# A change to a kernel

A Trainium2 kernel in raw Bass. Each change is traced through the code before it is run; then its result is given, and at the end why.

## The inputs

From the reference program:

~~~python
kernel_name = 'mk_gnn_resnorm_d2_gnn_r16_b51d02'
~~~

The reference program's inputs, by name, type and shape:

~~~text
x: float32 [6250, 32]
src: int32 [106250]
dst: int32 [106250]
edge_attr_3: float32 [106250, 3]
edge_weight: float32 [106250]
edge_weight1: float32 [106250, 1]
L0_gnn_Wl: float32 [3, 32, 256]
L0_gnn_bl: float32 [3, 256]
L0_gnn_Wr: float32 [3, 32, 256]
L0_gnn_br: float32 [3, 256]
L0_gnn_att: float32 [3, 8, 32]
L0_gnn_conv_bias: float32 [3, 32]
L0_gnn_bn_gamma: float32 [3, 32]
L0_gnn_bn_beta: float32 [3, 32]
L1_gnn_w1: float32 [1, 64]
L1_gnn_b1: float32 [64]
L1_gnn_w2: float32 [64, 384]
L1_gnn_b2: float32 [384]
~~~

## The kernel

This version passes the check below. Parts that the changes do not touch are left out, as marked.

~~~python
# ... lines 1 to 3 stand in the diff
import numpy as np
from concourse import mybir
P = 128
N, C, H, LAYERS, E = 6250, 32, 8, 3, 106250
BLOCKS = -(-N // P)
NB = 4 * -(-BLOCKS // 4)
PAIR = 2 * P
PAIRS = -(-E // PAIR)
ROWS = PAIRS + 1
S6 = 6
BODIES = 8
GS = S6 * BODIES
NBODIES = 2 * -(-(PAIRS + BLOCKS - 1) // (2 * S6))
GROUPS = -(-NBODIES // BODIES)
LASTB = NBODIES - (GROUPS - 1) * BODIES
NS = NBODIES * S6
NSP = -(-NS // P) * P
KQ = NSP // P
J = 3
CH = 16
CW = J * PAIR
C1 = C + 1
HC = H * C
AGG = H * C1 + H
ZW = HC + H
# ... lines 29 to 32 left out
SELF = NB // 2
ZS = SELF + NS
QS = NS // J + SELF
AGGS = NS + GROUPS + 1
NUMBERS = NS + 2
LAG = 3
AHEAD = 8
WIDE = 8 + 8 * 5
ALU = mybir.AluOpType
ACT = mybir.ActivationFunctionType
AX = mybir.AxisListType
# ... lines 44 to 49 stand in the diff
    with ctx:
        def sb(name, shape, dt=F32):
            return ctx.enter_context(nc.sbuf_tensor(name, shape, dt))
        def sem(name):
            return ctx.enter_context(nc.semaphore(name))
# ... lines 55 to 61 left out
        w_rows = dram("w_rows", (1, NSP * PAIR))
        v_edges = dram("v_edges", (P, NSP * 2 * 3))
        xn = sb("xn", [P, NB, C])
        hn = sb("hn", [P, NB, C])
# ... lines 66 to 72 stand in the diff
        ident = sb("ident", [P, P])
        iota_f = sb("iota_f", [P, P])
        iota_p = sb("iota_p", [P, 1])
        mask_c = sb("mask_c", [P, CH])
# ... lines 77 to 82 left out
        atts = sb("atts", [P, LAYERS, HC])
# ... lines 84 to 90 left out
        xs = sb("xs", [P, 2, GS, 2, C1])
        dr = sb("dr", [P, S6, PAIR], BF16)
# ... lines 93 to 101 stand in the diff
        pg = sb("pg", [P, J * 2, CH, H])
        mg = sb("mg", [P, J * 2, CH, H])
        fl = sb("fl", [P, 3 * CW + 1], BF16)
# ... lines 105 to 121 left out
        xp = sb("xp", [P, 2, 2, HC])
# ... lines 123 to 126 left out
        psum = ctx.enter_context(nc.psum_tensor("psum", [P, 8, 512], F32))
        def z_ps(r, lo=0, hi=ZW):
            return psum[:, 2 * r:2 * r + 2, lo:hi]
# ... lines 130 to 178 left out
        bsum2 = in_xs([LAYERS * ZW])
        bhb = in_xs([LAYERS * ZW], BF16)
        srow = in_acc([KQ, PAIR], I32)
# ... lines 182 to 188 stand in the diff
        lastr = px[:].rearrange("p a b c -> p (a b c)")[:, 0:KQ * PAIR].rearrange("p (q e) -> p q e", q=KQ)
# ... lines 190 to 199 left out
        tq = in_l1([3, 6, 24])
# ... lines 201 to 213 stand in the diff
        s_set = sem("s_set")
# ... lines 215 to 225 left out
        gat = [sem(f"gat{s}") for s in range(S6)]
        drl = [sem(f"drl{h}") for h in range(2)]
        front_done = sem("front_done")
        xt_done = sem("xt_done")
        xs_done = sem("xs_done")
        z_done = sem("z_done")
# ... lines 232 to 238 stand in the diff
        px_done = sem("px_done")
        pm_done = sem("pm_done")
        agg_done = sem("agg_done")
        acc_done = sem("acc_done")
# ... lines 243 to 267 left out
        gb_done = sem("gb_done")
# ... lines 269 to 271 left out
        h_done = sem("h_done")
# ... lines 273 to 296 left out
        abs1_done = sem("abs1_done")
# ... lines 298 to 303 stand in the diff
        flat_d = dlocs.rearrange("o (q p e) -> p (o q) e", q=KQ, p=P)
# ... lines 305 to 307 left out
        def _(sp):
            sp.dma_start(dsti, dst.rearrange("r e -> (r e)").rearrange("(p e) -> p e", p=P)).then_inc(s_in, 16)
            sp.dma_start(xn[:, 0:BLOCKS, :], x).then_inc(s_in, 16)
            for k in range(3):
                sp.dma_start(wz[32 * k:32 * k + 32, :, 0:HC], Wr.rearrange("l c k -> c l k")).then_inc(s_wt, 16)
            sp.dma_start(wz[96:128, :, 0:HC], Wl.rearrange("l c k -> c l k")).then_inc(s_wt, 16)
            sp.dma_start(watt, att.rearrange("l h c -> (l h c)").partition_broadcast(P)).then_inc(s_wt, 16)
            sp.dma_start(bsum.rearrange("p (l z) -> p l z", l=LAYERS)[:, :, 0:HC], bl.partition_broadcast(P)).then_inc(s_wt, 16)
            sp.dma_start(bsum2.rearrange("p (l z) -> p l z", l=LAYERS)[0:96, :, 0:HC], br.partition_broadcast(96)).then_inc(s_wt, 16)
# ... lines 317 to 347 left out
            def load_places(l, g, i):
                for half in range(2):
                    n = steps_of(l, g, i, 3 * half)
                    k0 = (g * BODIES + i) * S6 + 3 * half
# ... lines 352 to 376 left out
            with sp.Fori(0, NS // S6) as i:
                for half in range(2):
                    k0 = i * S6 + 3 * half
# ... lines 380 to 386 left out
        def _(pool):
# ... lines 388 to 410 left out
            def attention_body(l, i, starts):
                k0 = i * 2 * S6
                for s in range(2 * S6):
# ... lines 414 to 416 left out
                    for t in range(2):
# ... lines 418 to 421 left out
                        if t == 0 and (s >= LAG or not starts):
                            to = rowsets[:, bass.ds((k0 + (2 * GS + s - LAG)) % (2 * GS), 1), :, 0:C].rearrange("p o q c -> p (o q) c") \
# ... lines 424 to 508 left out
        def _(pe):
# ... lines 510 to 517 left out
            pe.matmul(psum[0:1, 3, 0:NSP], rd[:, 0:1], mask, start=True, stop=True).then_inc(s_pe, 1)
            pe.wait_ge(s_set, FIELDS)
            pe.wait_ge(s_rows2, 16 * 2 * KQ)
            for r in range(2 * KQ):
# ... lines 522 to 526 left out
                for f in range(3):
                    last = pe.transpose(psum[:, 5 + 2 * (r % 2), f * P:f * P + P],
                                        vrow.rearrange("p q (e f) -> p q e f", f=3)[:, q, e, f], ident[:])
                last.then_inc(s_tr, 1)
            pe.sem_inc(front_done, AHEAD)
            pe.sem_inc(z_done, AHEAD)
# ... lines 533 to 551 stand in the diff
                              start=True, stop=False)
# ... lines 553 to 588 stand in the diff
                pe.wait_ge(c_ends, q + 1)
                pe.matmul(psum[0:H, 6, 0:4 * CH], sel_h[:], ends[:].rearrange("p a c -> p (a c)"),
# ... lines 591 to 594 left out
                pe.matmul(psum[:, 7, 0:2 * CH], sel_ht[:], carry[:, :, 0:CH], start=True, stop=True).then_inc(c_bk, 1)
# ... lines 596 to 598 left out
                for j in range(J):
                    for k in range(2):
                        last = pe.transpose(tp_ps(j)[:, k * P:(k + 1) * P], run_f[:, (2 * j + k) * P:(2 * j + k + 1) * P], ident[:])
                    last.then_inc(c_tp, 1)
                if more:
                    early_fronts(l, g + 1, (2,))
# ... lines 605 to 614 stand in the diff
                for e in range(2):
                    last = pe.transpose(xt_ps(r)[:, e * P:(e + 1) * P], xw[:, r, e, :], ident[:])
                last.then_inc(front_done, 1)
            def transposed_sums(l, m, r):
                pe.wait_ge(gb_done, AHEAD + l * SELF + m + 1)
                pe.wait_ge(at_done, AHEAD + l * SELF + m - 1)
                for e in range(2):
                    for j in range(2):
                        last = pe.transpose(psum[:, 2 * r, e * HC + j * P:e * HC + (j + 1) * P], gb[:, r, e, j * P:(j + 1) * P], ident[:])
                last.then_inc(gt_done, 1)
            def layer_output(l, m, r):
                pe.wait_ge(at_done, AHEAD + l * SELF + m + 1)
                pe.wait_ge(h_done, AHEAD + l * SELF + m - 1)
                for e in range(2):
                    for j in range(2):
                        last = pe.matmul(psum[:, 4 + r, e * C:(e + 1) * C], at[:, r, e * HC + j * P:e * HC + (j + 1) * P],
                                         wn[:, bass.ds(l, 1), j, :].rearrange("p o c -> p (o c)"),
                                         start=(j == 0), stop=(j == 1))
                last.then_inc(o_done, 1)
            with pe.Fori(0, LAYERS) as l:
# ... lines 635 to 641 stand in the diff
                    pe_group(l, g, True, True)
                pe_maxima(l, GROUPS - 2, True)
                pe_group(l, GROUPS - 1, True, True, LASTB)
                for i in range(LASTB, BODIES):
                    pe_body(l, GROUPS - 1, i, False, True, True)
                pe_maxima(l, GROUPS - 1, False)
                pe_group(l, GROUPS, False, True, LASTB)
                for r in range(2):
# ... lines 650 to 660 stand in the diff
                        transposed_sums(l, i * 2 + r + 1, 1 - r)
                        layer_output(l, i * 2 + r, r)
                transposed_sums(l, SELF - 1, 1)
                layer_output(l, SELF - 2, 0)
                layer_output(l, SELF - 1, 1)
                for k in range(2):
                    pe.wait_ge(n_sum, 2 * l + k + 1)
                    pe.matmul(psum[:, 6 + k, 0:C], ones[:], hsum[:, k, :], start=True, stop=True).then_inc(n_all, 1)
# ... lines 669 to 671 left out
            def radial(k, r):
# ... lines 673 to 675 left out
                for e in range(2):
                    rows = hid[:, r, e * P:(e + 1) * P]
                    last = pe.matmul(psum[:, 2 * r + e, 0:HC + P], rows, w2e[:], start=True, stop=True)
                last.then_inc(rr_done, 1)
            def sum_messages(k, s, batch):
# ... lines 681 to 691 left out
                for e in range(2):
                    last = pe.matmul(parts[:, :, 8], oh[:, r, e, :], msg[:, s // 3, 2 * (s % 3) + e, 0:C], start=(e == 0), stop=(e == 1))
# ... lines 694 to 711 left out
        def _(act):
            op = nc.scalar
            act.sem_inc(xt_done, AHEAD)
            act.sem_inc(lin_done, AHEAD)
            act.sem_inc(pm_done, AHEAD)
            act.sem_inc(abs_done, AHEAD)
            act.sem_inc(relu_done, AHEAD)
# ... lines 719 to 763 stand in the diff
                for i in range(n, n + more_b):
                    act_body(l, g, i, False, b, False, i == n + more_b - 1)
# ... lines 766 to 773 stand in the diff
                    act.wait_ge(c_sub, q * J + j + 1)
                    op.activation(pg[:, 2 * j:2 * j + 2], lg[:, 2 * j:2 * j + 2], ACT.Exp).then_inc(c_pg, 1)
                act.wait_ge(c_mg, (q + 1) * J)
            def self_rows(l, m, r):
                act.wait_ge(front_done, AHEAD + l * ZS + NS + m - 1)
                pair = bass.ds(m * 2, 2) if not isinstance(m, int) else slice(m * 2, m * 2 + 2)
                op.copy(xw[:, r, :, 0:C], xn[:, pair, :])
                op.copy(xw[:, r, :, 96:128], xn[:, pair, :]).then_inc(xw_done, 1)
            def self_keep(l, m, r):
                act.wait_ge(front_done, AHEAD + l * ZS + NS + m + 1)
                act.wait_ge(z_done, AHEAD + l * ZS + NS + m - 1)
# ... lines 785 to 792 stand in the diff
                    act_group(l, g, True, True)
                act_maxima(l, GROUPS - 2, True)
                act_group(l, GROUPS - 1, True, True, LASTB, BODIES - LASTB)
# ... lines 796 to 799 left out
                with act.Fori(0, SELF // 2 - 1) as i:
                    for r in range(2):
                        self_keep(l, i * 2 + r, r)
# ... lines 803 to 813 stand in the diff
                    for r in range(2):
                        m = l * SELF + i * 2 + r
                        act.wait_ge(gt_done, AHEAD + m + 1)
                        act.wait_ge(o_done, AHEAD + m - 1)
                        op.copy(at[:, r, 0:2 * HC], psum[:, 2 * r, 0:2 * HC]).then_inc(at_done, 1)
                act.wait_ge(n_var, l + 1)
                op.activation(hsum[:, 2, :], hsum[:, 2, :], ACT.Sqrt).then_inc(n_sqrt, 1)
            for counter in (hid_done, oh1_done, abs1_done, fq_done):
                act.sem_inc(counter, AHEAD)
# ... lines 823 to 831 left out
            def one_hot1(k, r):
                act.wait_ge(ag1_done, AHEAD + k - 1)
                act.wait_ge(oh1_done, AHEAD + k)
                for e in range(2):
                    last = op.activation(dist[:, e, :], iota_f[:], ACT.Abs, bias=ndloc[:, bass.ds(k, 1), e])
# ... lines 837 to 867 left out
        def _(v):
# ... lines 869 to 872 left out
            op.memset(ones[:], 1.0)
# ... lines 874 to 879 stand in the diff
            op.tensor_scalar(ident[:], iota_f[:], iota_p[:, 0:1], None, ALU.is_equal)
# ... lines 881 to 921 left out
            op.tensor_copy(rd[:, 1:2], psum[0:BLOCKS - 1, 1, 1:2])
            seq(op.tensor_copy(col, psum[0:BLOCKS - 1, 1, 0:2]))
            seq(op.tensor_scalar(mask, iota_k[0:BLOCKS - 1], col[:, 0:1], None, ALU.is_ge))
# ... lines 925 to 931 stand in the diff
            seq(op.tensor_copy(tci, tcol))
# ... lines 933 to 1006 left out
            op.memset(slope[:, 2:3], 1.0)
# ... lines 1008 to 1111 stand in the diff
                v.wait_ge(fl_done, 16 * q + 16)
                op.tensor_scalar(ends[:, 2, :], mask_c[:], open_f[:, CW - 1:CW], None, ALU.mult)
# ... lines 1114 to 1117 left out
            def maxima(l, g, more):
# ... lines 1119 to 1135 left out
                op.tensor_scalar(fhot[:], iota_f[0:H, :], first[:, bass.ds(g, 1)], None, ALU.is_equal)
                v.wait_ge(c_bk, q + 1)
                seq(op.tensor_tensor(back[:], psum[:, 7, 0:2 * CH].rearrange("p (a c) -> p a c", a=2),
# ... lines 1139 to 1145 stand in the diff
                seq(op.tensor_tensor(fix[:, 1:2], carried[0:H, 0:1], run_f[0:H, 0:1], ALU.subtract))
# ... lines 1147 to 1150 left out
                for j in range(J):
                    v.wait_ge(c_tp, q * J + j + 1)
# ... lines 1153 to 1158 left out
                for j in range(J):
                    lasts = laste[:, bass.ds(g * GS, GS), :].rearrange("p (c j) e -> p j e c", j=J)[:, j]
                    op.tensor_tensor(mg[:, 2 * j:2 * j + 2], tp_ps(j).rearrange("p (e c h) -> p e c h", e=2, c=CH),
                                     lasts.unsqueeze(3).to_broadcast([P, 2, CH, H]), ALU.mult).then_inc(c_mg, 1)
# ... lines 1163 to 1183 left out
            def residuals(l, i):
                v.wait_ge(o_done, AHEAD + l * SELF + i * 2 + 2)
                here = hn[:, bass.ds(i * 4, 4), :] if not isinstance(i, int) else hn[:, i * 4:i * 4 + 4, :]
                rows = xn[:, bass.ds(i * 4, 4), :] if not isinstance(i, int) else xn[:, i * 4:i * 4 + 4, :]
# ... lines 1188 to 1191 left out
            with v.Fori(0, LAYERS) as l:
# ... lines 1193 to 1208 left out
                dve_group(l, GROUPS - 1, True, True, LASTB)
                running(l, GROUPS - 1)
                maxima(l, GROUPS - 1, False)
# ... lines 1212 to 1224 stand in the diff
                seq(op.tensor_scalar(g0, den, 0.0, -BIG, ALU.is_equal, ALU.mult))
# ... lines 1226 to 1322 left out
            for counter in (pa_done, pr_done, pb_done, dm_done, dt_done, t_done, q_done, rp_done, msg_done, ad_done):
                v.sem_inc(counter, HELD)
            v.sem_inc(l1_go, 1)
            def prepare(i, half, batch):
                for s in range(3 * half, 3 * half + 3):
                    v.wait_ge(gat[s], 32 * LAYERS * NBODIES + 32 * i + 32)
                f5 = feat[:, 3 * half:3 * half + 3].rearrange("p s e f -> p (s e) f")[:, :, 16:56].rearrange("p n (i v) -> p n i v", i=5)
                unit5 = unit[:, bass.ds(i * S6 + 3 * half, 3)].rearrange("p s e i -> p (s e) i")
                v.wait_ge(dt_done, HELD + batch)
                op.tensor_tensor(tq[:, 0].rearrange("p n (i v) -> p n i v", i=3), f5[:, :, 0:3],
                                 unit5[:, :, 0:3].unsqueeze(3).to_broadcast([P, 6, 3, 8]), ALU.mult).then_inc(dm_done, 1)
            def scalar_product(i, half, batch):
                v.wait_ge(pa_done, HELD + i * S6 + 3 * half - 3)
                v.wait_ge(dm_done, HELD + batch + 1)
# ... lines 1337 to 1346 stand in the diff
                op.tensor_tensor(pa[:, r].rearrange("p e (u t) -> p e u t", t=16),
                                 z_ps(r, 0, 256).rearrange("p e (u t) -> p e u t", t=16),
                                 feat[:, s, :, 0:16].unsqueeze(2).to_broadcast([P, 2, 16, 16]), ALU.mult).then_inc(pa_done, 1)
                if summed is not None:
                    add_messages(summed, b)
                v.wait_ge(q_done, HELD + batch + 1)
                v.wait_ge(fq_done, AHEAD + batch + 1)
                v.wait_ge(ag1_done, AHEAD + k + 1 - S6)
                op.tensor_tensor(
                    pb[:, s].rearrange("p e i (u t) -> p e i u t", t=16),
                    z_ps(r, HC, HC + P).rearrange("p e (u t) -> p e u t", t=16).unsqueeze(2).to_broadcast([P, 2, 3, 8, 16]),
                    gq[:, half, n:n + 2].unsqueeze(3).to_broadcast([P, 2, 3, 8, 16]), ALU.mult).then_inc(pb_done, 1)
                if following is not None:
                    prepare(*following)
                v.wait_ge(pa_done, HELD + k + 1)
                if s % 3 == 0:
                    v.wait_ge(ag1_done, AHEAD + k - 3)
                op.tensor_reduce(msg[:, half, n:n + 2, 24:40], pa[:, r].rearrange("p e (u t) -> p e u t", t=16), AX.X, ALU.add).then_inc(pr_done, 1)
                if following is not None:
                    scalar_product(*following)
                if adds is not None:
                    sum_inputs(adds, (s + 3) % S6)
# ... lines 1369 to 1374 left out
            def sum_inputs(k, s):
                v.wait_ge(ag1_done, AHEAD + k + 1)
                v.wait_ge(ad_done, HELD + k)
                op.tensor_reduce(rp, sums_ps(s % 2), AX.X, ALU.add).then_inc(rp_done, 1)
            def add_messages(k, b):
                v.wait_ge(rp_done, HELD + k + 1)
                sums = acc1[:, bass.ds(b, 1), :].rearrange("p o c -> p (o c)")
                op.tensor_tensor(sums, sums, rp, ALU.add).then_inc(ad_done, 1)
            def two_batches(i, starts):
# ... lines 1384 to 1394 stand in the diff
            for s in range(3):
                products(s, s, 0, following=(0, 1, 1) if s == 2 else None)
            messages(0, 0, 0)
            two_batches(0, True)
# ... lines 1399 to 1410 stand in the diff
                                 acc1[:, :, 0:24].rearrange("p b (i u) -> p b i u", i=3), ALU.add))
# ... lines 1412 to 1437 left out
~~~

## The check

Each version is built for the chip and then run in the instruction-level simulator with its race detector on. The run must end, and the outputs must be finite and agree with the reference within bounds. A version can fail by a data race, a semaphore race, a deadlock, NaN or inf, wrong values, a read of memory that it has not written, or a refusal by the build. The simulator fills memory that was never written with NaN and refuses most reads of bytes that still belong to an earlier tile. The race detector takes semaphore waits and drains, with what follows from them, as order. Queue order serves between TensorE's matmuls and transposes, except in the row-tile case below; on another engine it does not order a compute instruction's write after an earlier compute instruction's read, whatever the distance. It also counts as data races, when nothing orders them, two engines on one PSUM bank and 32-partition quadrant, reads included; two matmuls from different row tiles of one tiling mode into one bank and quadrant; and two Pool instructions in which different Q7 cores both read or both write the same 16 partitions, the cores being counted from each operand's start partition. A wait on an engine's compute instruction covers its earlier compute instructions. Most reads of SBUF or PSUM bytes last written under another tensor's name are refused, padding included.

## Change 1, to the kernel above

~~~diff
--- before.py
+++ after.py
@@ -1,3 +1,4 @@
+import itertools
 from contextlib import ExitStack
 from math import pi, sqrt
 import concourse.bass as bass
@@ -44,6 +45,8 @@
 F32, BF16, I32 = mybir.dt.float32, mybir.dt.bfloat16, mybir.dt.int32
 def steps_of(l, g, i, s):
     return l * NS + (g * BODIES + i) * S6 + s
+def pin(engine, count):
+    return count if isinstance(count, int) else engine.snap(count)
 def gatv2_program(nc, x, src, dst, edge_w, edge_v, Wl, bl, Wr, br, att, conv_bias, gamma, beta,
                   w1, b1, w2, b2, out):
     ctx = ExitStack()
@@ -66,7 +69,7 @@
         x3 = sb("x3", [P, NB, 3 * C], BF16)
         acc = sb("acc", [P, NB, AGG])
         self_l = sb("self_l", [P, NB, H])
-        brow = sb("brow", [1, NSP], I32)
+        brow = sb("brow", [1, (NBODIES + 2) * 8], I32)
         srci = sb("srci", [P, NSP, 2], I32)
         ndloc = sb("ndloc", [P, NSP, 2])
         laste = sb("laste", [P, NSP, 2])
@@ -93,9 +96,8 @@
         oht = sb("oht", [P, S6, PAIR], BF16)
         xt = sb("xt", [P, 2, PAIR])
         dist = sb("dist", [P, 2, P])
-        u = sb("u", [P, 2, 2, HC])
-        lr = sb("lr", [P, 2, J, 2, H])
-        lin = sb("lin", [P, 2, J, 2, H])
+        u = sb("u", [P, 2, 2, H, C1])
+        u_flat = u[:].rearrange("p a b h c -> p (a b h c)")[:, 0:4 * HC]
         oh = sb("oh", [P, 3, 2, P])
         px = sb("px", [P, 3, 2, AGG])
         lg = sb("lg", [P, J * 2, CH, H])
@@ -182,7 +184,7 @@
         drow = in_acc([KQ, PAIR], I32)
         dl = in_xs([KQ, PAIR])
         srcf = in_xs([KQ, PAIR])
-        key = u[:].rearrange("p a b c -> p (a b) c")
+        key = u_flat.rearrange("p (q e) -> p q e", q=KQ)
         kw = gate[:].rearrange("p a b c -> p (a b c)")[:, 0:KQ * (PAIR + 2)].rearrange("p (q e) -> p q e", q=KQ)
         dlb = gate[:].rearrange("p a b c -> p (a b c)")[:, KQ * (PAIR + 2):KQ * (PAIR + 2 + P)].bitcast(BF16).rearrange("p (q e) -> p q e", q=KQ)
         valid = gb[:].rearrange("p a b c -> p (a b c)")[:, 0:KQ * PAIR].rearrange("p (q e) -> p q e", q=KQ)
@@ -201,13 +203,13 @@
         gq = in_l1([2, 6, 3, 16])
         msg = in_l1([2, 6, C + 8])
         stat = in_l1([4, NB])
-        pa = u[:]
+        pa = u_flat.rearrange("p (r e c) -> p r e c", r=2, e=2)
         hid = xt
         w2e = sb("w2e", [P, 384])
         pb = xs[:].rearrange("p a b c d -> p (a b c d)")[:, 0:S6 * 768].rearrange("p (a e i x) -> p a e i x", a=S6, e=2, i=3)
         w2raw = xs[:].rearrange("p a b c d -> p (a b c d)")[0:65, 2048:2048 + 384]
         w1c = sb("w1c", [64, 2])
-        kwins = [t[:].rearrange("p a b c -> p (a b c)")[:, 0:CW + 2] for t in (xp, u)]
+        kwins = [xp[:].rearrange("p a b c -> p (a b c)")[:, 0:CW + 2], u_flat[:, 0:CW + 2]]
         s_in = sem("s_in")
         s_wt = sem("s_wt")
         s_iota = sem("s_iota")
@@ -232,7 +234,6 @@
         u_done = sem("u_done")
         r_done = sem("r_done")
         lin_done = sem("lin_done")
-        l_done = sem("l_done")
         oht_done = sem("oht_done")
         abs_done = sem("abs_done")
         relu_done = sem("relu_done")
@@ -298,6 +299,11 @@
         ag1_done = sem("ag1_done")
         passed = sem("passed")
         s_out = sem("s_out")
+        names = itertools.count()
+        def blocks_from(engine, t, j, n):
+            regs = [engine.alloc_register(f"block{next(names)}") for _ in range(n)]
+            engine.load(regs, brow[0:1, t * 8 + j:t * 8 + j + n] if isinstance(t, int) else brow[0:1, bass.ds(t * 8 + j, n)])
+            return [engine.snap(r, donate=True, min_val=0, max_val=BLOCKS - 1) for r in regs]
         block = ctx.enter_context(nc.Block())
         flat_w = w_rows.rearrange("o (q p e) -> p (o q) e", q=KQ, p=P)
         flat_k = keys[:, 1:1 + NSP * PAIR].rearrange("o (q p e) -> p (o q) e", q=KQ, p=P)
@@ -533,19 +539,19 @@
             pe.sem_inc(agg_done, AHEAD)
             pe.sem_inc(gt_done, AHEAD)
             pe.sem_inc(o_done, AHEAD)
-            def front(l, k, s, t):
+            def front(zk, mk, s, gathered, b):
                 r = s % 2
-                pe.wait_ge(gat[s], 32 * t + 32)
-                pe.wait_ge(xt_done, AHEAD + l * ZS + k - 1)
+                pe.wait_ge(gat[s], gathered + 32)
+                pe.wait_ge(xt_done, AHEAD + zk - 1)
                 for e in range(2):
                     pe.transpose(xt_ps(r)[:, e * P:(e + 1) * P], xg[:, s, e, :], ident[:])
-                b = pe.value_load(brow[0:1, bass.ds(k, 1)], min_val=0, max_val=BLOCKS - 1)
-                pe.wait_ge(oht_done, AHEAD + l * NS + k + 1)
+                pe.wait_ge(oht_done, AHEAD + mk + 1)
                 pe.matmul(xt_ps(r)[0:96, 0:PAIR], x3[:, bass.ds(b, 1), :].rearrange("p o c -> p (o c)"),
                           oht[:, s, :], start=True, stop=True).then_inc(front_done, 1)
-            def zed(l, n, r):
-                pe.wait_ge(xt_done, AHEAD + l * ZS + n + 1)
-                pe.wait_ge(lin_done, AHEAD + l * ZS + n - 1)
+            def zed(l, zn, r):
+                pe.wait_ge(xt_done, AHEAD + zn + 1)
+                pe.wait_ge(u_done, AHEAD + zn - 1)
+                pe.wait_ge(lin_done, AHEAD + zn - 1)
                 for e in range(2):
                     out_z = z_ps(r)[:, e, :]
                     pe.matmul(out_z, xt[:, r, e * P:(e + 1) * P], wz[:, bass.ds(l, 1), :].rearrange("p o z -> p (o z)"),
@@ -553,36 +559,41 @@
                     last = pe.matmul(out_z, ones_b[:], bz[:, bass.ds(l, 1), :].rearrange("p o z -> p (o z)"),
                                      start=False, stop=True)
                 last.then_inc(z_done, 1)
-            def aggregate(l, g, k, s):
+            def aggregate(m, added, s):
                 r = s % 2
-                m = l * NS + k
                 pe.wait_ge(relu_done, AHEAD + m + 1)
+                pe.wait_ge(pm_done, AHEAD + m + 1)
                 pe.wait_ge(px_done, AHEAD + m + 1)
-                pe.wait_ge(pm_done, AHEAD + m + 1)
-                pe.wait_ge(acc_done, AHEAD + l * AGGS + 2 + g + k - 1)
+                pe.wait_ge(acc_done, AHEAD + added + 1)
                 for e in range(2):
                     last = pe.matmul(agg_ps(r), oh[:, s % 3, e, :], px[:, s % 3, e, :], start=(e == 0), stop=(e == 1))
                 last.then_inc(agg_done, 1)
             def pe_body(l, g, i, a, b, ends_group):
                 k0 = (g * BODIES + i) * S6
-                t = l * NBODIES + g * BODIES + i
+                gathered = pin(pe, (l * NBODIES + g * BODIES + i) * 32)
+                z0 = pin(pe, l * ZS + k0)
+                m0 = pin(pe, l * NS + k0)
+                added = pin(pe, l * AGGS + g - 1 + k0 - GS)
+                fronts = min(S6, S6 - 4 if ends_group else S6) if a else 0
+                at_blocks = blocks_from(pe, g * BODIES + i + 1, 0, fronts) if fronts else None
                 for s in range(S6):
-                    if a and (s + 4 < S6 or not ends_group):
-                        front(l, k0 + s + 4, (s + 4) % S6, t + (s + 4) // S6)
+                    if s < fronts:
+                        front(z0 + (s + 4), m0 + (s + 4), (s + 4) % S6, gathered + 32 * ((s + 4) // S6), at_blocks[s])
                     if b:
-                        aggregate(l, g - 1, k0 - GS + s, s)
+                        aggregate(m0 + (s - GS), added + s, s)
                     if a and (s + 2 < S6 or not ends_group):
-                        zed(l, k0 + s + 2, s % 2)
+                        zed(l, z0 + (s + 2), s % 2)
             def pe_group(l, g, a, b, n=BODIES):
                 with pe.Fori(0, n - 1) as i:
                     pe_body(l, g, i, a, b, False)
                 pe_body(l, g, n - 1, a, b, True)
             def early_fronts(l, g, steps):
                 for s in steps:
-                    front(l, g * GS + s, s, l * NBODIES + g * BODIES)
+                    b = blocks_from(pe, g * BODIES, 2 + s, 1)[0]
+                    front(l * ZS + g * GS + s, l * NS + g * GS + s, s, (l * NBODIES + g * BODIES) * 32, b)
             def pe_maxima(l, g, more):
                 q = l * GROUPS + g
-                pe.wait_ge(l_done, AHEAD + l * QS + ((g + 1) * CH if more else NS // J))
+                pe.wait_ge(r_done, AHEAD + l * ZS + ((g + 1) * GS if more else NS))
                 for k in range(2 * J):
                     last = pe.transpose(lt_ps[:, k * P:(k + 1) * P], lg[:, k].rearrange("p c h -> p (c h)"), ident[:])
                 last.then_inc(c_lt, 1)
@@ -605,10 +616,10 @@
                 pe.wait_ge(c_fd, q + 1)
                 pe.matmul(psum[:, 6, 0:H], fhot[:], fixd[:], start=True, stop=True).then_inc(c_fn, 1)
                 if more:
-                    zed(l, (g + 1) * GS, 0)
+                    zed(l, l * ZS + (g + 1) * GS, 0)
                     early_fronts(l, g + 1, (3,))
                     pe.wait_ge(c_mg, (q + 1) * J)
-                    zed(l, (g + 1) * GS + 1, 1)
+                    zed(l, l * ZS + (g + 1) * GS + 1, 1)
             def self_front(l, m, r):
                 pe.wait_ge(xw_done, AHEAD + l * SELF + m + 1)
                 pe.wait_ge(xt_done, AHEAD + l * ZS + NS + m - 1)
@@ -635,7 +646,7 @@
                 pe.wait_ge(x3_new, l + 1)
                 early_fronts(l, 0, (0, 1, 2, 3))
                 for s in range(2):
-                    zed(l, s, s)
+                    zed(l, l * ZS + s, s)
                 pe_group(l, 0, True, False)
                 with pe.Fori(1, GROUPS - 1) as g:
                     pe_maxima(l, g - 1, True)
@@ -650,11 +661,11 @@
                     self_front(l, r, r)
                 with pe.Fori(0, SELF // 2 - 1) as i:
                     for r in range(2):
-                        zed(l, NS + i * 2 + r, r)
+                        zed(l, l * ZS + NS + i * 2 + r, r)
                     for r in range(2):
                         self_front(l, i * 2 + 2 + r, r)
                 for r in range(2):
-                    zed(l, NS + SELF - 2 + r, r)
+                    zed(l, l * ZS + NS + SELF - 2 + r, r)
                 transposed_sums(l, 0, 0)
                 with pe.Fori(0, SELF // 2 - 1) as i:
                     for r in range(2):
@@ -719,45 +730,45 @@
             act.sem_inc(xw_done, AHEAD)
             act.sem_inc(at_done, AHEAD)
             act.wait_ge(s_ready, 2)
-            def one_hot(l, k, r):
-                act.wait_ge(agg_done, AHEAD + l * NS + k - 2)
-                act.wait_ge(relu_done, AHEAD + l * NS + k)
+            def one_hot(m, k, r):
+                act.wait_ge(agg_done, AHEAD + m - 2)
+                act.wait_ge(relu_done, AHEAD + m)
                 for e in range(2):
                     last = op.activation(dist[:, e, :], iota_f[:], ACT.Abs,
                                          bias=ndloc[:, bass.ds(k, 1), e])
                 last.then_inc(abs_done, 1)
-                act.wait_ge(abs_done, AHEAD + l * NS + k + 1)
+                act.wait_ge(abs_done, AHEAD + m + 1)
                 op.activation(oh[:, r], dist[:], ACT.Relu, bias=1.0, scale=-1.0).then_inc(relu_done, 1)
-            def keep(l, g, i, k, s):
+            def keep(zk, s):
                 r = s % 2
-                act.wait_ge(front_done, AHEAD + l * ZS + k + 1)
-                act.wait_ge(z_done, AHEAD + l * ZS + k - 1)
+                act.wait_ge(front_done, AHEAD + zk + 1)
+                act.wait_ge(z_done, AHEAD + zk - 1)
                 op.copy(xt[:, r, :], xt_ps(r)[:, 0:PAIR]).then_inc(xt_done, 1)
-            def linear(l, n, r, q, c, j):
-                if j == 0:
-                    act.wait_ge(l_done, AHEAD + l * QS + q - 1)
-                act.wait_ge(u_done, AHEAD + l * ZS + n + 1)
-                op.copy(lin[:, c, j], z_ps(r, HC, ZW)).then_inc(lin_done, 1)
-            def weights_of(l, g, i, s):
-                k0 = (g * BODIES + i) * S6
+            def linear(zn, r):
+                act.wait_ge(z_done, AHEAD + zn + 1)
+                act.wait_ge(r_done, AHEAD + zn - 1)
+                op.copy(u[:, r, :, :, C], z_ps(r, HC, ZW)).then_inc(lin_done, 1)
+            def weights_of(m, k, i, s):
                 c, j = i * 2 + s // J, s % J
-                one_hot(l, k0 + s, s % 3)
+                one_hot(m, k, s % 3)
                 op.copy(px[:, s % 3, :, H * C1:AGG],
                         mg[:, 2 * j:2 * j + 2, bass.ds(c, 1), :].rearrange("p e o h -> p e (o h)")).then_inc(pm_done, 1)
             def act_body(l, g, i, a, b, ends_group, ends_b=None):
-                k0 = (g * BODIES + i) * S6
+                k0 = pin(act, (g * BODIES + i) * S6)
+                z0 = pin(act, l * ZS + k0)
+                m0 = pin(act, l * NS + k0 - GS)
                 for s in range(S6):
+                    if a:
+                        linear(z0 + s, s % 2)
                     if b and (s + 1 < S6 or not (ends_group if ends_b is None else ends_b)):
-                        weights_of(l, g - 1, i, s + 1)
-                    if a:
-                        linear(l, k0 + s, s % 2, (g * BODIES + i) * 2 + s // J, s // J, s % J)
+                        weights_of(m0 + (s + 1), k0 + (s + 1 - GS), i, s + 1)
                     if a and (s + 3 < S6 or not ends_group):
-                        keep(l, g, i, k0 + s + 3, s + 3)
+                        keep(z0 + (s + 3), s + 3)
             def act_group(l, g, a, b, n=BODIES, more_b=0):
                 if a:
-                    keep(l, g, 0, g * GS + 2, 2)
+                    keep(l * ZS + g * GS + 2, 2)
                 if b:
-                    weights_of(l, g - 1, 0, 0)
+                    weights_of(l * NS + (g - 1) * GS, (g - 1) * GS, 0, 0)
                 with act.Fori(0, n - 1) as i:
                     act_body(l, g, i, a, b, False)
                 act_body(l, g, n - 1, a, b, True, more_b == 0)
@@ -766,8 +777,8 @@
             def act_maxima(l, g, more):
                 q = l * GROUPS + g
                 if more:
-                    keep(l, g + 1, 0, (g + 1) * GS, 0)
-                    keep(l, g + 1, 0, (g + 1) * GS + 1, 1)
+                    keep(l * ZS + (g + 1) * GS, 0)
+                    keep(l * ZS + (g + 1) * GS + 1, 1)
                 act.wait_ge(c_fx, q + 1)
                 op.activation(fix[:, 2:3], fix[:, 1:2], ACT.Exp).then_inc(c_fe, 1)
                 for j in range(J):
@@ -785,8 +796,8 @@
                 op.copy(xt[:, r, :], xt_ps(r)[:, 0:PAIR]).then_inc(xt_done, 1)
             with act.Fori(0, LAYERS) as l:
                 act.wait_ge(x_new, l + 1)
-                keep(l, 0, 0, 0, 0)
-                keep(l, 0, 0, 1, 1)
+                keep(l * ZS, 0)
+                keep(l * ZS + 1, 1)
                 act_group(l, 0, True, False)
                 with act.Fori(1, GROUPS - 1) as g:
                     act_maxima(l, g - 1, True)
@@ -803,11 +814,11 @@
                     for r in range(2):
                         self_rows(l, i * 2 + 2 + r, r)
                     for r in range(2):
-                        linear(l, NS + i * 2 + r, r, NS // J + i * 2 + r, r, 0)
+                        linear(l * ZS + NS + i * 2 + r, r)
                 for r in range(2):
                     self_keep(l, SELF - 2 + r, r)
                 for r in range(2):
-                    linear(l, NS + SELF - 2 + r, r, NS // J + SELF - 2 + r, r, 0)
+                    linear(l * ZS + NS + SELF - 2 + r, r)
                 act.wait_ge(f_exp, l + 1)
                 op.activation(gate[:, 0:2], gate[:, 0:2], ACT.Exp).then_inc(f_gate, 1)
                 with act.Fori(0, SELF // 2) as i:
@@ -874,6 +885,7 @@
             op.memset(ones_b[:], 1.0)
             op.memset(bz[:], 0.0)
             op.memset(zero1[:], -2.0)
+            op.memset(brow[:], 0)
             op.memset(cnt, 0.0)
             op.memset(xn[:, BLOCKS:NB, :], 0.0)
             v.wait_ge(s_iota, 6)
@@ -925,7 +937,9 @@
             v.sem_inc(s_set, 1)
             v.wait_ge(s_pe, 3)
             steps = psum[:, 2, 0:2 * KQ].rearrange("p (q t) -> p q t", t=2)
-            op.tensor_copy(brow[:], psum[0:1, 3, 0:NSP])
+            by_body = brow[:].rearrange("o (t j) -> o t j", j=8)
+            op.tensor_copy(by_body[:, 0, 2:S6], psum[0:1, 3, 0:S6 - 2])
+            op.tensor_copy(by_body[:, 1:NBODIES + 1, 0:S6], psum[0:1, 3, S6 - 2:S6 - 2 + NS].rearrange("o (t j) -> o t j", j=S6))
             op.tensor_scalar(bcol, steps[:, :, 0], float(P), None, ALU.mult)
             seq(op.tensor_tensor(tcol, kcol, steps[:, :, 1], ALU.add))
             seq(op.tensor_scalar(tcol, tcol, float(PAIRS), None, ALU.min))
@@ -1008,104 +1022,81 @@
             op.memset(real[:, BLOCKS - 1:NB], 0.0)
             seq(None)
             op.tensor_scalar(real[:, BLOCKS - 1:BLOCKS], iota_p[:], float(N - (BLOCKS - 1) * P), None, ALU.is_lt)
-            for counter in (u_done, r_done, l_done, oht_done, px_done, acc_done, gb_done, h_done):
+            for counter in (u_done, r_done, oht_done, px_done, acc_done, gb_done, h_done):
                 v.sem_inc(counter, AHEAD)
             v.sem_inc(c_end, 1)
             v.wait_ge(s_flst, 16 * GROUPS)
             seq(None)
             v.sem_inc(s_ready, 1)
-            def one_hot_t(l, g, i, k, s):
-                v.wait_ge(drl[s // 3 % 2], 16 * (l * NBODIES + g * BODIES + i + s // S6) + 16)
-                v.wait_ge(front_done, AHEAD + l * ZS + k + 1 - S6)
+            def one_hot_t(loaded, zk, s):
+                v.wait_ge(drl[s // 3 % 2], loaded + 16 * (s // S6) + 16)
+                v.wait_ge(front_done, AHEAD + zk + 1 - S6)
                 op.tensor_scalar(oht[:, s % S6, :], dr[:, s % S6, :], iota_p[:, 0:1], None, ALU.is_equal).then_inc(oht_done, 1)
-            def weighted(l, n, r):
-                v.wait_ge(z_done, AHEAD + l * ZS + n + 1)
-                v.wait_ge(r_done, AHEAD + l * ZS + n - 1)
+            def weighted(l, zn, r):
+                v.wait_ge(z_done, AHEAD + zn + 1)
+                v.wait_ge(r_done, AHEAD + zn - 1)
                 op.scalar_tensor_tensor(
-                    u[:, r], z_ps(r, 0, HC), 0.0,
-                    atts[:, bass.ds(l, 1), :].to_broadcast([P, 2, HC]), ALU.max, ALU.mult).then_inc(u_done, 1)
-            def over_channels(l, n, r, q, c, j):
-                if j == 0:
-                    v.wait_ge(l_done, AHEAD + l * QS + q - 1)
-                v.wait_ge(u_done, AHEAD + l * ZS + n + 1)
-                op.tensor_reduce(lr[:, c, j], u[:, r].rearrange("p e (h c) -> p e h c", h=H), AX.X, ALU.add).then_inc(r_done, 1)
-            def logits(l, n, c, steps, to):
-                v.wait_ge(r_done, AHEAD + l * ZS + n + 1)
-                v.wait_ge(lin_done, AHEAD + l * ZS + n + 1)
-                op.tensor_tensor(to, lr[:, c, 0:steps].rearrange("p j e h -> p (j e) h"),
-                                 lin[:, c, 0:steps].rearrange("p j e h -> p (j e) h"), ALU.add).then_inc(l_done, 1)
-            def chunk_logits(l, g, i, half):
-                n = ((g * BODIES + i) * 2 + half) * J + J - 1
-                logits(l, n, half, J, lg[:, :, bass.ds(i * 2 + half, 1), :].rearrange("p k o h -> p (k o) h"))
-            def weigh_rows(l, g, i, k, s):
+                    u[:, r, :, :, 0:C], z_ps(r, 0, HC).rearrange("p e (h c) -> p e h c", h=H), 0.0,
+                    atts[:, bass.ds(l, 1), :].rearrange("p o (h c) -> p o h c", h=H).to_broadcast([P, 2, H, C]),
+                    ALU.max, ALU.mult).then_inc(u_done, 1)
+            def over_channels(zn, r, to):
+                v.wait_ge(u_done, AHEAD + zn + 1)
+                v.wait_ge(lin_done, AHEAD + zn + 1)
+                op.tensor_reduce(to, u[:, r], AX.X, ALU.add).then_inc(r_done, 1)
+            def logits_at(c, j):
+                return lg[:, 2 * j:2 * j + 2, bass.ds(c, 1) if not isinstance(c, int) else slice(c, c + 1), :].rearrange("p e o h -> p e (o h)")
+            def weigh_rows(m, ring, i, s):
                 r, c, j = s % 3, i * 2 + s // J, s % J
-                m = l * NS + k
                 v.wait_ge(xs_done, AHEAD + m + 1)
                 v.wait_ge(agg_done, AHEAD + m - 2)
-                rows = xs[:, bass.ds((l * GROUPS + g) % 2, 1), bass.ds(i * S6 + s, 1), :, :].rearrange("p o q e c -> p (o q e) c")
+                rows = xs[:].rearrange("p g s q c -> p (g s) q c")[:, bass.ds(ring + s, 1), :, :].rearrange("p o e c -> p (o e) c")
                 op.tensor_tensor(
                     px[:, r, :, 0:H * C1].rearrange("p e (h c) -> p e h c", h=H),
                     rows.unsqueeze(2).to_broadcast([P, 2, H, C1]),
                     pg[:, 2 * j:2 * j + 2, bass.ds(c, 1), :].rearrange("p e o h -> p e (o h)").unsqueeze(3).to_broadcast([P, 2, H, C1]),
                     ALU.mult).then_inc(px_done, 1)
-            def block_at(k):
-                return v.value_load(brow[0:1, bass.ds(k, 1)], min_val=0, max_val=BLOCKS - 1)
-            def add_sums(l, g, k, r, b):
-                v.wait_ge(agg_done, AHEAD + l * NS + k + 1)
-                v.wait_ge(acc_done, AHEAD + l * AGGS + 2 + g + k)
+            def add_sums(m, added, r, b):
+                v.wait_ge(agg_done, AHEAD + m + 1)
+                v.wait_ge(acc_done, AHEAD + added + 2)
                 sums = acc[:, bass.ds(b, 1), :].rearrange("p o a -> p (o a)")
                 op.tensor_tensor(sums, sums, agg_ps(r), ALU.add).then_inc(acc_done, 1)
             def dve_body(l, g, i, a, b, starts_group, ends_group):
                 k0 = (g * BODIES + i) * S6
-                ahead = None
+                z0 = pin(v, l * ZS + k0) if a else None
+                loaded = pin(v, (l * NBODIES + g * BODIES + i) * 16) if a else None
+                if b:
+                    m0 = pin(v, l * NS + k0 - GS)
+                    added = pin(v, l * AGGS + g - 1 + k0 - GS)
+                    ring = pin(v, (l * GROUPS + g - 1) % 2 * GS + i * S6)
                 for s in range(S6):
-                    r = s % 2
-                    adds = b and (s > 1 or not starts_group)
+                    if a:
+                        weighted(l, z0 + s, s % 2)
                     if b:
-                        weigh_rows(l, g - 1, i, k0 - GS + s, s)
-                    if adds and not a:
-                        add_sums(l, g - 1, k0 - GS + s - 2, r, block_at(k0 - GS + s - 2))
-                    if adds and a and s == 0:
-                        ahead = block_at(k0 - GS - 2)
-                    if a and s == 0:
-                        one_hot_t(l, g, i, k0 + 5, 5)
-                    if a and s == 0 and not starts_group:
-                        chunk_logits(l, g, i - 1, 1)
-                    if adds and a:
-                        add_sums(l, g - 1, k0 - GS + s - 2, r, ahead)
-                    if a and s == J:
-                        chunk_logits(l, g, i, 0)
-                    if a and s > 0 and (s + 5 < S6 or not ends_group):
-                        one_hot_t(l, g, i, k0 + s + 5, s + 5)
+                        weigh_rows(m0 + s, ring, i, s)
+                    if b and s == 0:
+                        at_blocks = blocks_from(v, (g - 1) * BODIES + i, 0, S6)
                     if a:
-                        weighted(l, k0 + s, r)
-                    if b and a and s + 1 < S6 and (s > 0 or not starts_group):
-                        ahead = block_at(k0 - GS + s - 1)
-                    if b and a and ends_group and s + 1 == S6:
-                        ahead = block_at(k0 - GS + s - 1)
-                    if a:
-                        over_channels(l, k0 + s, r, (g * BODIES + i) * 2 + s // J, s // J, s % J)
-                return ahead
+                        over_channels(z0 + s, s % 2, logits_at(i * 2 + s // J, s % J))
+                    if b and (s > 1 or not starts_group):
+                        add_sums(m0 + (s - 2), added + (s - 2), s % 2, at_blocks[s])
+                    if a and (s + 5 < S6 or not ends_group):
+                        one_hot_t(loaded, z0 + (s + 5), s + 5)
             def dve_group(l, g, a, b, n=BODIES):
                 dve_body(l, g, 0, a, b, True, False)
                 with v.Fori(1, n - 1) as i:
                     dve_body(l, g, i, a, b, False, False)
-                ahead = dve_body(l, g, n - 1, a, b, False, True)
-                whole = a and b and n == BODIES
-                if whole:
-                    last = block_at(g * GS - 1)
-                if a:
-                    chunk_logits(l, g, n - 1, 1)
+                dve_body(l, g, n - 1, a, b, False, True)
                 if a and b:
                     for i in range(n, BODIES):
                         dve_body(l, g, i, False, True, False, True)
                 if b:
-                    k = min(g * GS, NS) if isinstance(g, int) else g * GS
-                    add_sums(l, g - 1, k - 2, 0, ahead if whole else block_at(k - 2))
-                    add_sums(l, g - 1, k - 1, 1, last if whole else block_at(k - 1))
+                    t = min(g * BODIES, NBODIES) if isinstance(g, int) else g * BODIES
+                    last = blocks_from(v, t, 0, 2)
+                    for s in range(2):
+                        add_sums(l * NS + t * S6 - 2 + s, l * AGGS + g - 1 + t * S6 - 2 + s, s, last[s])
             def early_places(l, g, steps):
                 for s in steps:
-                    one_hot_t(l, g, 0, g * GS + s, s)
+                    one_hot_t((l * NBODIES + g * BODIES) * 16, l * ZS + g * GS + s, s)
             open_f, open_b = fl[:, CW + 1:2 * CW + 1], fl[:, 2 * CW + 1:3 * CW + 1]
             def running(l, g):
                 q = l * GROUPS + g
@@ -1139,7 +1130,7 @@
                                      mask_c[:].unsqueeze(1).to_broadcast([P, 2, CH]), ALU.mult))
                 seq(op.tensor_reduce(carried[:], back[:], AX.X, ALU.add))
                 op.scalar_tensor_tensor(run_f[:], open_f, carried[:, 0:1], run_f[:], ALU.add, ALU.max)
-                b = v.value_load(brow[0:1, bass.ds(g * GS, 1)], min_val=0, max_val=BLOCKS - 1)
+                b = blocks_from(v, g * BODIES, 2, 1)[0]
                 seq(None)
                 seq(op.scalar_tensor_tensor(run_f[:], open_b, carried[:, 1:2], run_f[:], ALU.add, ALU.max))
                 v.sem_inc(c_t, 1)
@@ -1212,13 +1203,11 @@
                 dve_group(l, GROUPS, False, True, LASTB)
                 with v.Fori(0, SELF // 2) as i:
                     for r in range(2):
-                        weighted(l, NS + i * 2 + r, r)
+                        weighted(l, l * ZS + NS + i * 2 + r, r)
                     for r in range(2):
-                        over_channels(l, NS + i * 2 + r, r, NS // J + i * 2 + r, r, 0)
-                    for r in range(2):
-                        logits(l, NS + i * 2 + r, r, 1, self_l[:, bass.ds(i * 4 + 2 * r, 2), :])
+                        over_channels(l * ZS + NS + i * 2 + r, r, self_l[:, bass.ds(i * 4 + 2 * r, 2), :])
                 v.wait_ge(acc_done, AHEAD + (l + 1) * AGGS)
-                v.wait_ge(l_done, AHEAD + (l + 1) * QS)
+                v.wait_ge(r_done, AHEAD + (l + 1) * ZS)
                 sums = acc[:, :, 0:H * C1].rearrange("p b (h c) -> p b h c", h=H)
                 den, top = sums[:, :, :, C], acc[:, :, H * C1:AGG]
                 g0, g1, g2, g3 = (gate[:, k] for k in range(4))
@@ -1337,10 +1326,11 @@
                 op.tensor_reduce(feat[:, 3 * half:3 * half + 3].rearrange("p s e f -> p (s e) f")[:, :, 0:8],
                                  tq[:, 0].rearrange("p n (i v) -> p n v i", i=3), AX.X, ALU.add).then_inc(dt_done, 1)
             def block_of(k):
-                return v.value_load(brow[0:1, bass.ds(k, 1)], min_val=0, max_val=BLOCKS - 1)
-            def products(k, s, batch, adds=None, summed=None, following=None):
+                t, j = k
+                return blocks_from(v, t, 2 + j if j < S6 - 2 else j - (S6 - 2) + 8, 1)[0]
+            def products(k, s, batch, adds=None, summed=None, following=None, home=None):
                 r, half, n = s % 2, s // 3, 2 * (s % 3)
-                b = block_of(summed) if summed is not None else None
+                b = block_of(home) if summed is not None else None
                 v.wait_ge(rr_done, AHEAD + k + 1)
                 v.wait_ge(dt_done, HELD + batch + 1)
                 v.wait_ge(pr_done, HELD + k - 1)
@@ -1384,11 +1374,11 @@
                 k = i * S6
                 for s in range(3):
                     products(k + 3 + s, 3 + s, 2 * i + 1, k + s, None if starts and s == 0 else k + s - 1,
-                             (i + 1, 0, 2 * i + 2) if s == 2 else None)
+                             (i + 1, 0, 2 * i + 2) if s == 2 else None, (i, s - 1) if s else (i - 1, S6 - 1))
                 messages(k + 3, 1, 2 * i + 1)
                 for s in range(3):
                     products(k + 6 + s, s, 2 * i + 2, k + 3 + s, k + 2 + s,
-                             (i + 1, 1, 2 * i + 3) if s == 2 else None)
+                             (i + 1, 1, 2 * i + 3) if s == 2 else None, (i, 2 + s))
                 messages(k + 6, 0, 2 * i + 2)
             prepare(0, 0, 0)
             scalar_product(0, 0, 0)
@@ -1399,12 +1389,12 @@
             with v.Fori(1, NS // S6 - 1) as i:
                 two_batches(i, False)
             for s in range(3):
-                products(NS - 3 + s, 3 + s, NS // 3 - 1, NS - S6 + s, NS - S6 + s - 1)
+                products(NS - 3 + s, 3 + s, NS // 3 - 1, NS - S6 + s, NS - S6 + s - 1, None, (NBODIES - 1, s - 1) if s else (NBODIES - 2, S6 - 1))
             messages(NS - 3, 1, NS // 3 - 1)
-            add_messages(NS - 4, block_of(NS - 4))
+            add_messages(NS - 4, block_of((NBODIES - 1, 2)))
             for s in range(3):
                 sum_inputs(NS - 3 + s, 3 + s)
-                add_messages(NS - 3 + s, block_of(NS - 3 + s))
+                add_messages(NS - 3 + s, block_of((NBODIES - 1, 3 + s)))
             v.wait_ge(ad_done, HELD + NS)
             seq(op.tensor_tensor(xn[:, :, 0:8], xn[:, :, 0:8], acc1[:, :, 24:32], ALU.add))
             seq(op.tensor_tensor(xn[:, :, 8:C].rearrange("p b (u i) -> p b i u", i=3), xn[:, :, 8:C].rearrange("p b (u i) -> p b i u", i=3),
~~~

### Trace

1. The hunks in order.
- `itertools` is imported, and `pin` snaps loop expressions into values.
- `brow` becomes [1, (NBODIES+2)*8] I32.
- `u` becomes [P,2,2,H,C1]; `lr`, `lin` and `l_done` go; `key`, `pa` and `kwins` view `u_flat`.
- `blocks_from` loads several `brow` entries into fresh registers.
- TensorE: `front`, `zed` and `aggregate` take pinned counts, `zed` also waits on `u_done`, and `pe_maxima` waits on `r_done`.
- ScalarE: `linear` waits on `z_done` and `r_done`, copies PSUM into `u[..., C]`, and moves ahead of `weights_of`.
- VectorE: `brow` gets a memset and two copies; `weighted` writes `u[..., 0:C]`; `over_channels` reduces into `lg` or `self_l`; the body is reordered; `block_of` takes (t, j).

2. Constants. BLOCKS = 49, NB = 52, PAIRS = 416, NBODIES = 2*ceil(464/12) = 78, GROUPS = 10, LASTB = 6, NS = 468, NSP = 512, KQ = 4, SELF = 26, ZS = 494, AGGS = 479. `key` is u_flat, 1024 elements as [4,256], as before. `u` grows by 128 bytes, `brow` by 512; `lr` and `lin` free 768.

3. Layout of `brow`. Row 0, columns 2..5, holds steps 0..3. Rows 1..78, columns 0..5, hold step 4+(t-1)*6+j = 6t-2+j; the source ends at column 472, below NSP.
- TensorE `blocks_from(pe, t+1, 0, fronts)` gives steps 6t+4+s, as `front` needs.
- `early_fronts` column 2+s gives 6t+s.
- `dve_body` row (g-1)*8+i, column s, gives k0-GS+s-2. Row 0, columns 0 and 1, hold memset zeros, unused since `starts_group` skips s<2.
- The tail with t = 78 gives steps 466 and 467.
- `block_of((i,4))` reads 8i+8, step 6i+4. `block_of((i,5))` gives 6i+5. For `starts`, s = 0, `summed` is None and nothing is read.
All indices match the old ones.

4. Is the memset ordered before the copies? Both run on VectorE. `seq(...)` calls stand between them, at `seq(op.tensor_copy(col, ...))` and the `mask` line. The body of `seq` is left out; its use after producers points to a wait or an explicit drain, and either covers earlier instructions. The two copies write disjoint columns. Readers come after `s_ready` or later `seq` calls, as the old `value_load` did.

5. Counts of the pinned waits. In `aggregate`, `added + s + 1` = l*AGGS+g-1+k0-GS+s+1, and the old value was l*AGGS+2+(g-1)+k-1. These are equal. In `add_sums`, `added+(s-2)+2` equals the old 2+(g-1)+k with k = k0-GS+s-2. `gathered + 32*((s+4)//6) + 32` and `loaded` also agree. `pe_maxima` waits for `r_done` at (g+1)*48, or 468 for the last group, which is the last reduce of the group. `ring + s` spans 0..95.

6. Who reads the z banks? `z_ps(r)` is `psum[:, 2r:2r+2, lo:hi]`, all 128 partitions. ZW = 264, so columns 0..255 and 256..263 sit in the same bank for each e.
- VectorE `weighted(zn)` reads `z_ps(r, 0, HC)` after `z_done >= zn+1` and `r_done >= zn-1`.
- ScalarE `linear(zn)` reads `z_ps(r, HC, ZW)` after the same two waits.
The old line `act.wait_ge(u_done, AHEAD + l * ZS + n + 1)` put the ScalarE read after the VectorE read. It is removed.

7. Does another wait restore that order? Take l = 0, g = 0, i = 0, s = 0, r = 0, banks 0 and 1.
- ScalarE has run `keep(0)`, `keep(1)` and `keep(2)`. These wait on `front_done` up to 8+3 and `z_done` up to 8+1.
- Fronts 0..2 wait on gathers, `xt_done` and `oht_done` from `early_places`. All of these precede `weighted(0)` on VectorE.
- `linear(0)` waits on `z_done >= 9` and `r_done >= 7`, the latter met by the AHEAD preload. Nothing there follows `weighted(0)`.
- VectorE `weighted(0)` waits on `z_done >= 9` and `r_done >= 7`, never on `lin_done`. Only the later `over_channels(0)` waits on `lin_done >= 9`.
Both reads are released by the same `z_done` increment, with no order in either direction.

8. A middle trip, s = 3 with b true. ScalarE's last waits are in `weights_of` (`agg_done >= m-2`) and `keep(zk = z0+5)`, which needs front z0+5 and `z_done >= z0+4`. That front needed `one_hot_t` for step z0+5, issued at VectorE s = 0. The `agg_done` wait reaches back to an earlier `weigh_rows`. `r_done >= zn-1` covers `over_channels(zn-2)`. None of these reaches `weighted(z0+3)`, so the gap recurs on every step. The self loop at NS+i*2+r has the same pair of waits.

9. What that overlap means. The Trainium skill, "PSUM — Partial Sum Buffer", states that a ScalarE read and a VectorE read on one bank and quadrant collide even at disjoint columns, raising `PSUM_COLLISION` and returning wrong data. The check counts two engines on one bank and quadrant as a data race, reads included. This pair qualifies at the first `zed` result.

10. Remaining hazards on `u`.
- `weighted` writes columns 0..31 and `linear` writes column 32 of each head; the bytes are disjoint.
- Both wait for `r_done >= zn-1`, the reduce of step zn-2, which last read slot r.
- `over_channels` waits for both writers, so all 33 columns are written before the read.
- `zed(zn)` now waits on both `u_done` and `lin_done` at zn-1, so TensorE's overwrite of the bank is ordered after both readers.

11. Writes to `lg`. `over_channels` of group g+1 overwrites `lg`, which the Exp in `act_maxima` reads. For j = 0 at step 0: `zed` of step 0 follows `c_fd` only, while step 1 follows `c_mg`. The old first `lg` write came at s = 3, after z of step 1. The new first write comes at s = 0. `weigh_rows` at s = 0 precedes it and reads `pg`, and VectorE increments `c_mg` itself. Whether VectorE waits on `c_pg` lies in lines left out. This would arise only at group 1, later than step 7.

12. Deadlock? `linear(s)` now precedes `weights_of(s+1)`. It needs `zed(s)`, issued at TensorE step s-2 after `aggregate(s-2)`, which needs `weights_of(s-2)` and `weigh_rows(s-2)`, both earlier in their queues. `over_channels(s)` needs only `linear(s)`. The chain has no cycle.

13. Build. The operands have at most four dims, and one input of `scalar_tensor_tensor` is in PSUM, which is legal. The ScalarE copy writes strided fp32 to SBUF. `blocks_from` and `pin` allocate more registers: up to six loads and four or five pins per traced body. The Trainium skill does not say how many registers an engine has or when they are freed, so no refusal follows from the printed lines.

14. Weighing. The indices and counts hold, and there is no wait cycle. The unordered ScalarE and VectorE reads of banks 0 and 1 are certain on every schedule, from step 0 of layer 0. The `lg` overwrite is only possible and comes later, and a register shortage at build cannot be shown. The forecast is a data race on the z banks of PSUM.

Verdict before the run: it fails with a data race (chance of passing: 5 in 100).

### Result

The version failed with a data race.

~~~text
PsumBankConflict: PSUM bank conflict (core 0): Activation READ(psum) and the earlier DVE READ(psum) both use PSUM bank 0, partitions 0-31, and nothing orders them: the earlier instruction is DVE instruction #245 and engine Activation is only synchronized with DVE instructions through #243.
Prior Instruction I-6154 : DVE TensorScalarPtr out=[dt.float32@u_set:[[1056, 128], [33, 16], [1, 32]]] in=[dt.float32@psum_set:[[4096, 128], [512, 2], [1, 256]], 0, dt.float32@atts_set:R[DVE_tmp_6159][[768, 128], [0, 2], [1, 256]]] op0=AluOpType.max reverse0=False op1=AluOpType.mult reverse1=False apply_transpose=False is_tensor_scalar_addr=False is_scalar_tensor_tensor=True is_tensor_tensor_scan=False negate_second_output=False  update:S[u_done]++1
Current Instruction I-3735 : ACT TensorCopy wait:S[r_done]>=R[Activation_tmp_3732] out=[dt.float32@u_set+32:[[1056, 128], [33, 16]]] in=[dt.float32@psum_set+256:[[4096, 128], [512, 2], [1, 8]]]  update:S[lin_done]++1
~~~

## Trying a fix

Steps 6 and 7 found this. I-3735 is `linear` reading `psum_set+256`; I-6154 is `weighted`, DVE instruction #245, reading columns 0 to 255. Activation is synchronized only through #243. A repair can order ScalarE's read after `weighted(zn)`, through `u_done`.

~~~diff
--- before.py
+++ after.py
@@ -746,5 +746,5 @@
                 op.copy(xt[:, r, :], xt_ps(r)[:, 0:PAIR]).then_inc(xt_done, 1)
             def linear(zn, r):
-                act.wait_ge(z_done, AHEAD + zn + 1)
+                act.wait_ge(u_done, AHEAD + zn + 1)
                 act.wait_ge(r_done, AHEAD + zn - 1)
                 op.copy(u[:, r, :, :, C], z_ps(r, HC, ZW)).then_inc(lin_done, 1)
~~~

`weighted(zn)` waits for its `z_done`, so one `u_done` wait orders both the matmul and VectorE's read before `linear`. The self loop shares the function. `zed` already waits for `lin_done`, closing the reverse side. `weighted` precedes `over_channels`, so no wait cycle appears. For `lg`, `over_channels` waits on `lin_done`, which follows ScalarE's earlier Exp reads. Orders in left-out lines remain the main risk. Chance of passing: 86 in 100.

The patched version passed the check.

The run confirms that the wait on `u_done` orders the two reads, and that no second fault, `lg` included, shows behind them. The patched version was not run on a chip. The patch cures the fault. It gives up the overlap of `linear` with `weighted` on one step. The kept `r_done` wait in `linear` adds no order, since `weighted` waits for the same count before it increments `u_done`.

## Why change 1 failed

The rule comes from the check's statement and from the Trainium skill, "PSUM — Partial Sum Buffer": two engines may not use one PSUM bank and quadrant unordered, reads included. The kernel before the change had the same two reads, and `act.wait_ge(u_done, AHEAD + l * ZS + n + 1)` protected them. A chip can be harmed as well: where the two reads overlap in time they collide, and colliding readers mostly get wrong data.

The trace in hindsight. Steps 6 and 7 decided it. Step 12 is false in saying that `over_channels(s)` needs only `linear(s)`: it also waits on `u_done` for `weighted(s)`, which stands before it in VectorE's queue, so no cycle follows. Step 13 is false in "four or five pins per traced body": `pe_body` pins four, `act_body` three, `dve_body` two to five. The run reached the simulator, so the register doubt of step 13 is settled. Step 4 rested on the left-out body of `seq`. Step 11 left the `lg` overwrite open, and step 14 is false in calling it "only possible": printed lines rule it out. On ScalarE the Exps of `act_maxima` come before `linear` of the next group, and `over_channels` waits on that `lin_done`, which covers them. The patched version keeps that `lg` write at s = 0, and the simulator found no race there.

To carry over. When a change rewrites the waits of an instruction that reads or writes PSUM, list every access by another engine to the same bank and quadrant, reads and writes alike, and confirm that waits order the two, directly or through other instructions. Two readers that wait on the same matmul semaphore are not ordered with each other by it, and disjoint columns do not help.
